# A change to a kernel

A Trainium2 kernel in raw Bass. Each change is traced through the code before it is run; then its result is given, and at the end why.

## The inputs

From the reference program:

~~~python
kernel_name = 'mk_decoder_postln_d1_seqx_r8_5469e0'
~~~

The reference program's inputs, by name, type and shape:

~~~text
x: float32 [16, 64, 512]
ctx_4096: float32 [16, 64, 512]
L0_attn_Wq: float32 [512, 512]
L0_attn_Wk: float32 [512, 128]
L0_attn_Wv: float32 [512, 128]
L0_attn_Wo: float32 [512, 512]
L0_xattn_Wq: float32 [512, 64]
L0_xattn_Wkv: float32 [1024, 64]
L0_xattn_Wout: float32 [64, 512]
L0_xattn_b_out: float32 [64]
L0_xattn_g: float32 [1, 64, 1]
L0_ffn_gate_w: float32 [16, 512]
L0_ffn_bias: float32 [16]
L0_ffn_Wg: float32 [16, 256, 512]
L0_ffn_Wu: float32 [16, 256, 512]
L0_ffn_Wd: float32 [16, 512, 256]
L0_ffn_Sg: float32 [256, 512]
L0_ffn_Su: float32 [256, 512]
L0_ffn_Sd: float32 [512, 256]
~~~

## The kernel

This version passes the check below. Parts that the changes do not touch are left out, as marked.

~~~python
from contextlib import ExitStack
import concourse.bass as bass
import concourse.mybir as mybir
import numpy as np
F32, F16, BF16, U32 = mybir.dt.float32, mybir.dt.float16, mybir.dt.bfloat16, mybir.dt.uint32
ALU = mybir.AluOpType
ACT = mybir.ActivationFunctionType
AX = mybir.AxisListType
B, S, H = 16, 64, 512
PAIRS = B // 2
HC = H // 128
NHQ, NHKV, D = 32, 8, 16
# ... lines 13 to 15 left out
E, TOPK, I = 16, 4, 256
EPS = 1e-5
WS = 64.0
NEG = -1e30
LANES, SUBS = 96, 2
BLOCK = LANES * SUBS
BLOCKS = -(-((B * S * TOPK + E * (BLOCK - 1)) // BLOCK) // 2) * 2
TILES = SUBS * BLOCKS
LEAST = -(-B * S * TOPK // (2 * BLOCK))
SEL_STEP, PAIRS_STEP, ROWS_STEP, TABLES_STEP = 9, 23, 27, 36
WEXP = 2 * I * HC + H * I // 128
# ... lines 27 to 30 left out
def decoder_layer(nc, d):
    ctx = ExitStack()
    with ctx:
        def sb(name, shape, dt=F32):
            return ctx.enter_context(nc.sbuf_tensor(name, shape, dt))
        pairs_stack = ExitStack()
        def sb_pairs(name, shape, dt=F32):
            return pairs_stack.enter_context(nc.sbuf_tensor(name, shape, dt))
        def sem(name):
            return ctx.enter_context(nc.semaphore(name))
# ... lines 41 to 43 left out
        xres = sb("xres", [128, PAIRS, H])
# ... lines 45 to 48 left out
        before = sb("before", [128, E, E])
# ... lines 50 to 104 left out
        qsum = sb_pairs("qsum", [128, 8, XH])
        qrec = sb_pairs("qrec", [128, 8, XH])
        q_e = sb_pairs("q_e", [128, 2, H])
# ... lines 108 to 114 stand in the diff
        osq = sb_pairs("osq", [128, H])
        ort = sb_pairs("ort", [128, H])
        y2 = sb_pairs("y2", [128, H])
        st2 = sb_pairs("st2", [128, 6])
        mv2 = sb_pairs("mv2", [128, 2])
        ln2 = sb_pairs("ln2", [128, 1])
        rstd2 = sb_pairs("rstd2", [128, 1])
# ... lines 122 to 128 stand in the diff
        px = ctx.enter_context(nc.psum_tensor("px", [128, 1024], F32))
        pgu = pk[:].rearrange("p (i c) -> p i c", i=2)
        py = px[:].rearrange("p (i c) -> p i c", i=2)
        pzt = pf[:, 0:256]
        s_const, s_wraw, s_wqkv, s_wh, s_wl = (sem(n) for n in ("s_const", "s_wraw", "s_wqkv", "s_wh", "s_wl"))
        s_setv, s_setp, s_seta = sem("s_setv"), sem("s_setp"), sem("s_seta")
        s_ld_xt, s_ld_x, s_ld_c, s_ld_ct = (sem(n) for n in ("s_ld_xt", "s_ld_x", "s_ld_c", "s_ld_ct"))
        s_xh, s_xl, s_qkv, s_rope, s_vbd = (sem(n) for n in ("s_xh", "s_xl", "s_qkv", "s_rope", "s_vbd"))
        s_qkt, s_qts, s_kbd, s_sc = (sem(n) for n in ("s_qkt", "s_qts", "s_kbd", "s_sc"))
        s_amax, s_asub, s_aexp, s_asum, s_arec = (sem(n) for n in ("s_amax", "s_asub", "s_aexp", "s_asum", "s_arec"))
        s_anorm, s_pt, s_pts, s_pv, s_ot, s_wo = (sem(n) for n in ("s_anorm", "s_pt", "s_pts", "s_pv", "s_ot", "s_wo"))
        s_ln1, s_rs1 = sem("s_ln1"), sem("s_rs1")
        s_ch, s_cl, s_x1h, s_x1l = (sem(n) for n in ("s_ch", "s_cl", "s_x1h", "s_x1l"))
        s_kmm, s_kmax, s_kexp, s_ktr, s_kts = (sem(n) for n in ("s_kmm", "s_kmax", "s_kexp", "s_ktr", "s_kts"))
        s_kx, s_kxs, s_m, s_krec, s_mts = (sem(n) for n in ("s_kx", "s_kxs", "s_m", "s_krec", "s_mts"))
        s_qmm, s_qmax, s_qsub, s_qexp, s_qsum, s_qrec = (sem(n) for n in ("s_qmm", "s_qmax", "s_qsub", "s_qexp", "s_qsum", "s_qrec"))
        s_qnorm, s_qtr, s_xq = (sem(n) for n in ("s_qnorm", "s_qtr", "s_xq"))
        s_fin, s_oc, s_osq, s_var, s_vln, s_rst = (sem(n) for n in ("s_fin", "s_oc", "s_osq", "s_var", "s_vln", "s_rst"))
# ... lines 147 to 158 stand in the diff
            iteration(1, True, True, True)
            with eng.Fori(2, PAIRS - 1) as j:
                iteration(j, True, True, True)
# ... lines 162 to 176 left out
        with nc.Block() as block:
            @block.sync
            def _(sp):
                def load_xt(j):
                    if due(j):
                        sp.wait_ge(s_xl, j)
                    sp.dma_start(xt_st[:], d["xt"][bass.ds(j, 1)].rearrange("o p c t -> (o p) c t")).then_inc(s_ld_xt, 16)
                def load_x(j):
                    if due(4 * j - 3):
                        sp.wait_ge(s_ln1, 4 * j - 3)
                    sp.dma_start(x_st[:], d["x"][bass.ds(j, 1)].rearrange("o p h -> (o p) h")).then_inc(s_ld_x, 16)
# ... lines 188 to 202 left out
                def store_x2(j):
                    sp.wait_ge(s_x2st, j + 1)
                    if due(16 * j):
                        sp.wait_ge(s_x2w, 16 * j)
                    sp.dma_start(x2_rows[bass.ds(128 * j, 128)], xres[:, bass.ds(j, 1), :].rearrange("p o h -> p (o h)")).then_inc(s_x2w, 16)
                sp.dma_start(w_in[:], d["wqkv"]).then_inc(s_wqkv, 16)
                load_xt(0)
                for name, tile in CONSTS:
                    sp.dma_start(tile[:], d[name]).then_inc(s_const, 16)
                for name, tile in RAW:
                    sp.dma_start(tile[:], d[name]).then_inc(s_wraw, 16)
                load_c(0)
                load_x(0)
                load_xt(1)
                iteration(0, 1)
                iteration(1, 1)
# ... lines 219 to 226 stand in the diff
                store_x2(PAIRS - 3)
# ... lines 228 to 234 stand in the diff
                    pe.wait_ge(s_xh, j + 1)
                    pe.wait_ge(s_xl, j + 1)
# ... lines 237 to 441 left out
            def _(act):
# ... lines 443 to 551 left out
                def score_out(j):
                    act.wait_ge(s_gate, j + 1)
                    act.activation(score[:, bass.ds(j, 1), :].rearrange("p o e -> p (o e)"), pf[:, 0:E], ACT.Copy,
                                   scale=-1 / WS).then_inc(s_score, 1)
# ... lines 556 to 633 left out
            def _(dve):
# ... lines 635 to 731 left out
                def norm2(j):
# ... lines 733 to 735 left out
                    dve.tensor_scalar(x2_st[:], y2[:], mv2[:, 0:1], rstd2[:], ALU.subtract, ALU.mult).then_inc(s_ln2, 1)
                def x2t_lo(j):
                    dve.wait_ge(s_xfh, j + 1)
                    dve.tensor_tensor(xf_l[:, bass.ds(j, 1)].rearrange("p o c t -> p (o c t)"), pf[:],
                                      xf_h[:, bass.ds(j, 1)].rearrange("p o c t -> p (o c t)"), ALU.subtract).then_inc(s_xfl, 1)
                def setup():
                    dve.wait_ge(s_const, 16 * len(CONSTS))
                    dve.tensor_copy(mask_q[:], mask_q_in).then_inc(s_setv, 1)
                    dve.tensor_copy(mask_k[:], mask_k_in).then_inc(s_setv, 1)
                    dve.wait_ge(s_wraw, 16 * len(RAW))
                    dve.tensor_reduce(bmean[:], xvec[:, 2:2 + XD], AX.X, ALU.add).then_inc(s_setv, 1)
                    dve.wait_ge(s_seta, SETA)
                    for raw, hi, lo in ((xw_in[:, 0, :], xwq_h[:], xwq_l[:]), (gw_in[:], gw_h[:], gw_l[:])):
                        dve.scalar_tensor_tensor(lo, raw, WS, hi, ALU.mult, ALU.subtract).then_inc(s_setv, 1)
                    dve.scalar_tensor_tensor(xwk_l[:], xw_in[:, 1, :], -1.0, xwk_h[:], ALU.mult, ALU.subtract).then_inc(s_setv, 1)
                def setup_values():
# ... lines 752 to 760 stand in the diff
                                          pmean[rows, :].unsqueeze(2).to_broadcast([64, XH, XD]), ALU.subtract).then_inc(s_setv, 1)
                def attention(j):
# ... lines 763 to 766 left out
                    dve.wait_ge(s_setv, SETM)
# ... lines 768 to 773 left out
                def iteration(j, attend, keys, prev):
                    for u in range(8):
# ... lines 776 to 806 left out
                            if u == 5:
                                a_total(j + 1, 1)
# ... lines 809 to 815 stand in the diff
                    dve.wait_ge(s_wh, c // 2 + 1)
                    dve.scalar_tensor_tensor(wqkv_l[:, c:c + 2, :], w_in[:, c:c + 2, :], WS, wqkv_h[:, c:c + 2, :],
                                             ALU.mult, ALU.subtract).then_inc(s_wl, 1)
                walk(dve, attention, iteration)
            @block.gpsimd
            def _(pool):
                def a_norm(j, b):
                    pool.wait_ge(s_arec, 2 * j + b + 1)
                    pool.tensor_tensor(prob[:, b], prob[:, b], arec[:, b, :].unsqueeze(2).to_broadcast([128, 16, S]),
                                       ALU.mult).then_inc(s_anorm, 1)
                def q_norm(j, u):
                    pool.wait_ge(s_qrec, 8 * j + u + 1)
                    q = q_e[:, u % 2, :].rearrange("p (h d) -> p h d", d=XD)
                    pool.tensor_tensor(q, q, qrec[:, u, :].unsqueeze(2).to_broadcast([128, XH, XD]),
                                       ALU.mult).then_inc(s_qnorm, 1)
                def keep_x2(j):
                    pool.wait_ge(s_ln2, 4 * j + 4)
                    pool.wait_ge(s_x2t, j + 1)
                    pool.tensor_copy(xres[:, bass.ds(j, 1), :].rearrange("p o h -> p (o h)"), x2_st[:]).then_inc(s_x2st, 1)
# ... lines 835 to 911 left out
        rstd3 = sb("rstd3", [128, PAIRS, 1])
        y3 = sb("y3", [128, 4, H])
        GUC = 2 * I * HC
        gu_raw = sb("gu_raw", [128, 2, GUC])
        dn_raw = sb("dn_raw", [128, 2, WEXP - GUC])
        sh_h = sb("sh_h", [128, WEXP], F16)
        sh_l = sb("sh_l", [128, WEXP], F16)
        tri = sb("tri", [128, 128], F16)
        count = sb("count", [128, 128])
        token = sb("token", [128, PAIRS])
# ... lines 922 to 935 left out
        wk = sb("wk", [128, PAIRS, TOPK])
        place = sb("place", [128, PAIRS, E])
# ... lines 938 to 954 stand in the diff
        ysb = sb("ysb", [128, 2 * SUBS, H])
        bg = sb("bg", [128, 2, BLOCK])
# ... lines 957 to 963 stand in the diff
        s_xt, s_gxh, s_gxl, s_guh, s_gul, s_dnh, s_dnl, s_stage, s_yo, s_add = (
            sem(n) for n in ("s_xt", "s_gxh", "s_gxl", "s_guh", "s_gul", "s_dnh", "s_dnl", "s_stage", "s_yo", "s_add"))
# ... lines 966 to 976 stand in the diff
        GU = [pk[:, 0:512], pk[:, 512:1024], px[:, 0:512], px[:, 512:1024]]
# ... lines 978 to 989 stand in the diff
                def load_gu(b, s):
                    e = sp.value_load(owner_i[0:1, bass.ds(b, 1)], min_val=0, max_val=E - 1)
                    sp.dma_start(gu_raw[:, s], d["wgu"][bass.ds(e * 128, 128)]).then_inc(s_ldgu[s], 16)
# ... lines 993 to 1002 stand in the diff
                            sp.wait_ge(s_gul, 4 * p + 2 * h + 4)
                            sp.sem_inc(s_passed_sp, 1)
                            load_gu(2 * p + h + 3, 1 - h)
                        if not last:
# ... lines 1007 to 1031 stand in the diff
                for sent in s_out:
                    sp.wait_ge(sent, 16 * (PAIRS // 4))
            @block.tensor
            def _(pe):
                def shared(tiles):
                    first, behind = tiles[0], tiles[-1] + 1
                    for i in range(first, behind + 2):
# ... lines 1039 to 1053 left out
                        if i >= first + 2:
                            pe.wait_ge(h_zl, i - 1)
                            if i >= 4:
                                pe.wait_ge(s_acc, i - 3)
                            for n, (x, w) in enumerate(((z_h, sh_h), (z_h, sh_l), (z_l, sh_h))):
                                for c in range(2):
# ... lines 1060 to 1066 stand in the diff
                    pe.matmul(pa[:, 16 * k:128], ones[:], sel[:, 0:PAIRS - k, :].rearrange("p i e -> p (i e)"),
                              start=False, stop=(k == PAIRS - 1))
                for k in range(PAIRS):
                    mm = pe.matmul(pa[:, 512:512 + E], ones[:], sel[:, k, :], start=(k == 0), stop=(k == PAIRS - 1))
                mm.then_inc(s_pos, 1)
                pe.wait_ge(s_shl, 3)
                shared(EARLY)
                for k in range(PAIRS * TOPK):
                    if k % (PAIRS * TOPK // 2) == 0:
# ... lines 1076 to 1082 stand in the diff
                    q = SUBS * h + sub
                    for c in range(HC):
                        mm = pe.transpose(XT[q % 2][:, LANES * c:LANES * c + LANES], xg[0:LANES, q, 128 * c:128 * c + 128],
                                          ident[0:LANES, 0:LANES])
                    mm.then_inc(s_xt, 1)
# ... lines 1088 to 1103 left out
                def pair(p, first, last):
                    for h in range(2):
                        pe.wait_ge(s_gxl, 2 * SUBS * p + SUBS * h + SUBS)
                        pe.wait_ge(s_gul, 4 * p + 2 * h + 2)
                        if not (first and h == 0):
                            pe.wait_ge(s_z, 2 * p + h)
                        gate_up(h)
                        for sub in range(SUBS):
                            if not (last and h == 1):
                                if h == 0:
                                    pe.wait_ge(s_ldx[SUBS + sub], 16 * p + 16)
                                else:
                                    pe.wait_ge(s_ldx[sub], 16 * p + 32)
                                pe.wait_ge(s_gxl, 2 * SUBS * p + SUBS * h + SUBS + sub - 1)
                                turn_x(1 - h, sub)
                        for sub in range(SUBS):
                            if not (first and h == 0):
                                if sub == 0:
                                    pe.wait_ge(s_zl, 2 * p + h)
                                    pe.wait_ge(s_dnl, 2 * p + h)
                                if not (first and h == 1 and sub < 2):
                                    pe.wait_ge(s_yo, 2 * SUBS * p + SUBS * h - SUBS + sub - 1)
                                project(1 - h, sub)
# ... lines 1127 to 1143 left out
                pe.wait_ge(s_yo, 2 * SUBS * n)
                shared(LATE)
            @block.scalar
            def _(act):
                act.wait_ge(s_route, 2)
                act.activation(score[:], score[:], ACT.Exp).then_inc(s_sco, 1)
                act.wait_ge(s_ldsh, 16)
                for lo, hi in SHARED:
                    act.activation(sh_h[:, lo:hi], sh_raw[:, lo:hi], ACT.Copy, scale=WS).then_inc(s_shh, 1)
                def shared(tiles):
                    first, behind = tiles[0], tiles[-1] + 1
                    for i in range(first, behind + 1):
                        if i < behind:
# ... lines 1157 to 1159 left out
                            act.activation(sg[:, i % 2, :], pgu[:, i % 2, 0:I], ACT.Silu, scale=1 / WS).then_inc(h_sg, 1)
                        if i > first:
                            act.wait_ge(h_zt, i)
                            if i >= 3:
                                act.wait_ge(h_y, i - 2)
                            act.activation(z_h[:, (i - 1) % 2].rearrange("p c t -> p (c t)"), pzt[:], ACT.Copy).then_inc(h_zh, 1)
# ... lines 1166 to 1173 stand in the diff
                def split_dn(s):
                    act.activation(w_h[:, s, GUC:WEXP], dn_raw[:, s], ACT.Copy, scale=WS).then_inc(s_dnh, 1)
                def split_x(h, sub):
                    act.activation(xg_h[:, h, :, LANES * sub:LANES * sub + LANES],
                                   XT[(SUBS * h + sub) % 2][:, 0:HC * LANES].rearrange("p (c t) -> p c t", c=HC), ACT.Copy).then_inc(s_gxh, 1)
                def out(h, sub):
                    q = SUBS * h + sub
                    act.activation(ysb[0:LANES, q], YB[q % 2][0:LANES], ACT.Copy, scale=1 / (WS * ZS)).then_inc(s_yo, 1)
                def pair(p, first, second, last):
                    for h in range(2):
                        if not (last and h == 1):
                            if h == 0:
                                act.wait_ge(s_ldgu[1], 16 * p + 16)
                            else:
                                act.wait_ge(s_ldgu[0], 16 * p + 32)
                            if not (first and h == 0):
                                act.wait_ge(s_gu, 4 * p + 2 * h)
                            split_gu(1 - h, 0)
                            split_gu(1 - h, 1)
                        act.wait_ge(s_lddn[h], 16 * p + 16)
                        if not first:
                            act.wait_ge(s_y, 2 * SUBS * p + SUBS * h - SUBS)
                        split_dn(h)
                        act.wait_ge(s_gu, 4 * p + 2 * h + 1)
                        if not (first and h == 0):
                            act.wait_ge(s_z, 2 * p + h)
                        act.activation(bg[:], gate_t, ACT.Silu, scale=1 / WS).then_inc(s_sg, 1)
                        if not (last and h == 1):
                            for sub in range(SUBS):
                                act.wait_ge(s_xt, 2 * SUBS * p + SUBS * h + SUBS + sub + 1)
                                split_x(1 - h, sub)
                        act.wait_ge(s_z, 2 * p + h + 1)
                        act.activation(bz_h[:, h], bz[:], ACT.Copy).then_inc(s_zh, 1)
                        if not (first and h == 0):
                            for sub in range(SUBS):
                                act.wait_ge(s_y, 2 * SUBS * p + SUBS * h - SUBS + sub + 1)
                                if h == 1 and not first:
                                    act.wait_ge(s_sty[sub], 16 * p)
                                if h == 0 and not second:
                                    act.wait_ge(s_sty[SUBS + sub], 16 * p - 16)
                                out(1 - h, sub)
                act.wait_ge(s_route, PAIRS_STEP)
# ... lines 1216 to 1221 left out
                for sub in range(SUBS):
                    act.wait_ge(s_xt, sub + 1)
# ... lines 1224 to 1228 left out
                pair(n - 1, False, False, True)
                for sub in range(SUBS):
                    act.wait_ge(s_y, 2 * SUBS * n - SUBS + sub + 1)
                    act.wait_ge(s_sty[SUBS + sub], 16 * n - 16)
                    out(1, sub)
# ... lines 1234 to 1254 stand in the diff
                def step(ins):
                    nonlocal steps
                    ins.then_inc(s_route, 1)
                    steps += 1
                    dve.wait_ge(s_route, steps)
                choices = [128, PAIRS, TOPK, E]
                def route(part):
                    if part == 0:
# ... lines 1263 to 1269 left out
                        for i in range(PAIRS):
                            dve.wait_ge(s_max, i + 1)
# ... lines 1272 to 1278 stand in the diff
                        step(dve.tensor_tensor(sel[:], pick[:, :, 0, :], pick[:, :, 1, :], ALU.add))
                        assert steps == SEL_STEP
                    if part == 1:
                        step(dve.tensor_reduce(total[:], top[:, :, 0:TOPK], AX.X, ALU.add))
# ... lines 1283 to 1302 left out
                        assert steps == ROWS_STEP
                    if part == 2:
                        step(dve.scalar_tensor_tensor(place[:], begin[:].unsqueeze(1).to_broadcast([128, PAIRS, E]), float(BLOCK),
                                                      pa[:, 0:128].rearrange("p (i e) -> p i e", e=E), ALU.mult, ALU.add))
# ... lines 1307 to 1313 stand in the diff
                        step(dve.scalar_tensor_tensor(lane[:], tile_in[:], -float(LANES), slot[:], ALU.mult, ALU.add))
                    if part == 4:
                        n = PAIRS * TOPK
                        dve.tensor_tensor(at_tile[:], count_h[:, 0:TILES].unsqueeze(1).to_broadcast([128, n, TILES]),
                                          tile_in[:].rearrange("p i k -> p (i k)").unsqueeze(2).to_broadcast([128, n, TILES]),
                                          ALU.is_equal).then_inc(s_put, 1)
                    if part == 5:
                        for half in range(2):
                            a, b = PAIRS // 2 * half, PAIRS // 2 * (half + 1)
                            m = PAIRS // 2 * TOPK
                            dve.tensor_tensor(at_lane[:, TOPK * a:TOPK * b], count_h[:, 0:LANES].unsqueeze(1).to_broadcast([128, m, LANES]),
                                              lane[:, a:b].rearrange("p i k -> p (i k)").unsqueeze(2).to_broadcast([128, m, LANES]),
                                              ALU.is_equal).then_inc(s_put, 1)
                step(dve.memset(ones[:], 1.0))
                route(0)
                for c, (lo, hi) in enumerate(SHARED):
                    dve.wait_ge(s_shh, c + 1)
                    dve.scalar_tensor_tensor(sh_l[:, lo:hi], sh_raw[:, lo:hi], WS, sh_h[:, lo:hi],
                                             ALU.mult, ALU.subtract).then_inc(s_shl, 1)
                def shared(i, first, behind):
                    if i < behind:
# ... lines 1335 to 1337 left out
                        dve.scalar_tensor_tensor(z[:, i % 2, :], pgu[:, i % 2, I:2 * I], ZS / WS, sg[:, i % 2, :],
                                                 ALU.mult, ALU.mult).then_inc(h_z, 1)
# ... lines 1340 to 1343 left out
                    if i >= first + 2:
                        dve.wait_ge(h_y, i - 1)
                        dve.scalar_tensor_tensor(xres[:, i - 2, :], py[:, i % 2, :], 1 / (WS * ZS), xres[:, i - 2, :],
                                                 ALU.mult, ALU.add).then_inc(s_acc, 1)
                route(1)
                for part in range(len(EARLY) + 2):
                    shared(part, 0, len(EARLY))
                    if part < 3:
                        route(2 + part)
# ... lines 1353 to 1361 stand in the diff
                                             ALU.mult, ALU.subtract).then_inc(s_gul, 1)
                def split_x(h, sub):
                    hi = xg_h[:, h, :, LANES * sub:LANES * sub + LANES]
# ... lines 1365 to 1373 stand in the diff
                        dve.wait_ge(s_dnh, 2 * p + h + 1)
                        dve.scalar_tensor_tensor(w_l[:, h, GUC:WEXP], dn_raw[:, h], WS, w_h[:, h, GUC:WEXP],
                                                 ALU.mult, ALU.subtract).then_inc(s_dnl, 1)
                        dve.wait_ge(s_sg, 2 * p + h + 1)
                        dve.wait_ge(s_gu, 4 * p + 2 * h + 2)
# ... lines 1379 to 1388 stand in the diff
                for piece in range(2):
                    dve.wait_ge(s_guh, piece + 1)
                    split_gu(0, piece)
# ... lines 1392 to 1460 stand in the diff
    cx = i["ctx_4096"].reshape(PAIRS, 128, H)
    wq = i["L0_attn_Wq"].reshape(H, NHKV, REP, D).transpose(0, 2, 1, 3).reshape(H, H)
    wo = i["L0_attn_Wo"].reshape(NHKV, REP, D, H).transpose(1, 0, 2, 3).reshape(REP, 128, H)
    wqkv = np.concatenate([wq, i["L0_attn_Wk"], i["L0_attn_Wv"]], 1)
# ... lines 1465 to 1475 left out
    wg, wu, wd = (np.concatenate([i["L0_ffn_S" + n][None], i["L0_ffn_W" + n]], 0) for n in "gud")
    gu = np.stack([wg, wu], 1).transpose(0, 3, 1, 2).reshape(E + 1, HC, 128, 2 * I).transpose(0, 2, 1, 3)
    down = wd.transpose(0, 2, 1).reshape(E + 1, I // 128, 128, H).transpose(0, 2, 1, 3)
    gu, down = gu.reshape(E + 1, 128, -1), down.reshape(E + 1, 128, -1)
# ... lines 1480 to 1487 stand in the diff
        "wqkv": c(wqkv.reshape(HC, 128, 768).transpose(1, 0, 2)), "wo": c(wo.transpose(1, 0, 2)),
        "xw": c(np.stack([dup(i["L0_xattn_Wq"].T), dup(xwkv[:H].T)], 1)),
        "wv": c(xwkv[H:].reshape(XH, XD, XD).transpose(1, 0, 2)),
        "wout": c(i["L0_xattn_Wout"].T.reshape(XH, XD, XD).transpose(1, 0, 2)),
# ... lines 1492 to 1509 left out
~~~

## The check

Each version is built for the chip and then run in the instruction-level simulator with its race detector on. The run must end, and the outputs must be finite and agree with the reference within bounds. A version can fail by a data race, a semaphore race, a deadlock, NaN or inf, wrong values, a read of memory that it has not written, or a refusal by the build. The simulator fills memory that was never written with NaN and refuses most reads of bytes that still belong to an earlier tile.

## Change 1, to the kernel above

~~~diff
--- before.py
+++ after.py
@@ -108,7 +108,6 @@
         x_q = sb_pairs("x_q", [128, 2, 4, H])
         mask_q_in = prob[:].rearrange("p b g m -> p (b g m)")[:, 0:128]
         mask_k_in = prob[:, 1, 0:NHKV, :]
-        zero = sb_pairs("zero", [128, H])
         w_in = k_t[:].rearrange("p b t c -> p (b t c)")[:, 0:HC * 768].rearrange("p (c n) -> p c n", c=HC)
         xw_in = x_q[:].rearrange("p b t c -> p (b t c)")[:, 0:2 * H].rearrange("p (c n) -> p c n", c=2)
         oc = sb_pairs("oc", [128, H])
@@ -122,7 +121,7 @@
         x2_st = sb_pairs("x2_st", [128, H])
         sh_raw = sh_raw_t[:]
         x2_rows = nc.dram_tensor("x2_rows", (B * S, H), F32, kind="Internal").ap()
-        y_rows = nc.dram_tensor("y_rows", (TILES * LANES, H), F32, kind="Internal").ap()
+        y_rows = nc.dram_tensor("y_rows", (B * S * TOPK, H), F32, kind="Internal").ap()
         pa = ctx.enter_context(nc.psum_tensor("pa", [128, 1536], F32))
         pf = ctx.enter_context(nc.psum_tensor("pf", [128, 512], F32))
         pk = ctx.enter_context(nc.psum_tensor("pk", [128, 1024], F32))
@@ -147,12 +146,12 @@
         s_ln2, s_rs2, s_x2st, s_x2t, s_xfh, s_xfl, s_gate, s_score = (
             sem(n) for n in ("s_ln2", "s_rs2", "s_x2st", "s_x2t", "s_xfh", "s_xfl", "s_gate", "s_score"))
         s_y2 = sem("s_y2")
-        s_zero, s_ldsh, s_x2w = sem("s_zero"), sem("s_ldsh"), sem("s_x2w")
+        s_ldsh, s_x2w = sem("s_ldsh"), sem("s_x2w")
         s_out = [sem(f"s_out{i}") for i in range(4)]
         s_route, s_gu, s_sg, s_z, s_zh, s_zl, s_y, s_acc = (
             sem(n) for n in ("s_route", "s_gu", "s_sg", "s_z", "s_zh", "s_zl", "s_y", "s_acc"))
         s_stat3, s_rs3, s_norm3 = sem("s_stat3"), sem("s_rs3"), sem("s_norm3")
-        SETA, SETV, SETM = 3, 15, 10
+        SETA, SETV, SETM = 3, 14, 9
         def walk(eng, attention, iteration):
             attention(0)
             iteration(0, True, True, False)
@@ -219,8 +218,6 @@
                 with sp.Fori(2, PAIRS - 2) as j:
                     iteration(j, 1)
                     store_x2(j - 2)
-                sp.dma_start(y_rows[2 * BLOCK * LEAST:].rearrange("(t p) h -> p t h", p=LANES),
-                             zero[0:LANES].unsqueeze(1).to_broadcast([LANES, TILES - 2 * SUBS * LEAST, H])).then_inc(s_zero, 16)
                 iteration(PAIRS - 2, 2)
                 store_x2(PAIRS - 4)
                 iteration(PAIRS - 1, 3)
@@ -228,7 +225,6 @@
                 sp.dma_start(sh_raw, d["wsh"]).then_inc(s_ldsh, 16)
                 store_x2(PAIRS - 2)
                 store_x2(PAIRS - 1)
-                sp.wait_ge(s_zero, 16)
             @block.tensor
             def _(pe):
                 def qkv(j):
@@ -752,9 +748,9 @@
                     dve.wait_ge(s_setp, 1)
                     dve.tensor_reduce(pmean[:], pf[:].rearrange("p (h o) -> p h o", o=XD), AX.X, ALU.add).then_inc(s_setv, 1)
                     dve.scalar_tensor_tensor(bc[:], bmean[:], -1 / XD, xvec[:, 0:1], ALU.mult, ALU.add).then_inc(s_setv, 1)
-                    dve.wait_ge(s_setv, 11)
+                    dve.wait_ge(s_setv, 10)
                     dve.tensor_scalar(pmean[:], pmean[:], 1 / XD, None, ALU.mult).then_inc(s_setv, 1)
-                    dve.wait_ge(s_setv, 13)
+                    dve.wait_ge(s_setv, 12)
                     for b in range(2):
                         rows = slice(64 * b, 64 * b + 64)
                         dve.tensor_tensor(pbd[rows, :, b, :], pf[rows, :].rearrange("p (h o) -> p h o", o=XD),
@@ -809,7 +805,6 @@
                         if prev and u == 5:
                             norm2_stats(j - 1)
                 dve.memset(vbd[:], 0.0).then_inc(s_setv, 1)
-                dve.memset(zero[:], 0.0).then_inc(s_setv, 1)
                 dve.memset(pbd[:], 0.0).then_inc(s_setv, 1)
                 dve.memset(eps[:], EPS).then_inc(s_setv, 1)
                 for c in range(0, HC, 2):
@@ -938,17 +933,21 @@
         slot = sb("slot", [128, PAIRS, TOPK])
         tile_in = sb("tile_in", [128, PAIRS, TOPK])
         lane = sb("lane", [128, PAIRS, TOPK])
-        slot_i = sb("slot_i", [128, PAIRS * TOPK], U32)
+        vacant = sb("vacant", [128, TILES])
+        order = sb("order", [128, TOPK])
         at_lane = sb("at_lane", [128, PAIRS * TOPK, LANES], F16)
         at_tile = sb("at_tile", [128, PAIRS * TOPK, TILES], F16)
+        at_pair = sb("at_pair", [128, PAIRS * TOPK, 2, TILES], F16)
         neg = sb("neg", [128, PAIRS, 1])
         owner = sb("owner", [128, BLOCKS, E])
         earlier = sb("earlier", [128, E, E])
         row_f = sb("row_f", [128, BLOCKS])
         ids = sb("ids", [128, TILES], U32)
+        ids_y = sb("ids_y", [128, TILES], U32)
         owner_f = sb("owner_f", [128, BLOCKS])
         owner_i = sb("owner_i", [128, BLOCKS], mybir.dt.int32)
         at_x = sb("at_x", [128, 2 * SUBS], U32)
+        at_y = sb("at_y", [128, 2 * SUBS], U32)
         xg = sb("xg", [128, 2 * SUBS, H])
         xg_h = sb("xg_h", [128, 2, HC, BLOCK], F16)
         xg_l = sb("xg_l", [128, 2, HC, BLOCK], F16)
@@ -957,7 +956,7 @@
         bz = sb("bz", [128, 2, BLOCK])
         bz_h = sb("bz_h", [128, 2, 2, BLOCK], F16)
         bz_l = sb("bz_l", [128, 2, 2, BLOCK], F16)
-        yg = sb("yg", [128, 8, H])
+        y_at = sb("y_at", [128, 3, TOPK * H])
         s_tab, s_sco, s_shh, s_shl, s_pos, s_ids = (
             sem(n) for n in ("s_tab", "s_sco", "s_shh", "s_shl", "s_pos", "s_ids"))
         h_gu, h_sg, h_z, h_zt, h_zh, h_zl, h_y = (sem(n) for n in ("h_gu", "h_sg", "h_z", "h_zt", "h_zh", "h_zl", "h_y"))
@@ -966,11 +965,12 @@
         s_ldgu, s_lddn = ([sem(f"{n}{i}") for i in range(2)] for n in ("s_ldgu", "s_lddn"))
         s_ldx, s_sty = ([sem(f"{n}{i}") for i in range(2 * SUBS)] for n in ("s_ldx", "s_sty"))
         s_neg = sem("s_neg")
+        s_xz, s_stage_y, s_kth = sem("s_xz"), sem("s_stage_y"), sem("s_kth")
         s_max, s_put, s_put_act = (sem(n) for n in ("s_max", "s_put", "s_put_act"))
         s_passed, s_passed_sp = sem("s_passed"), sem("s_passed_sp")
         s_yg = [sem(f"s_yg{i}") for i in range(8)]
         EARLY, LATE = range(0, PAIRS // 2), range(PAIRS // 2, PAIRS)
-        LATE_SLOTS = ((4, 5, 6), (7,), (8,), (9,))
+        LATE_SLOTS = ((4, 5, 6, 7), (8, 9), (), ())
         SHARED = [(1024 * c, 1024 * (c + 1)) for c in range(3)]
         PIECES = [(0, GUC // 2), (GUC // 2, GUC)]
         XT = [pa[:, 0:512], pa[:, 512:1024]]
@@ -978,12 +978,14 @@
         gate_t = pk[:].rearrange("p (i c) -> p i c", i=2)[:, :, 0:BLOCK]
         up_t = px[:].rearrange("p (i c) -> p i c", i=2)[:, :, 0:BLOCK]
         YB = [pf[:], pa[:, 1024:1536]]
+        YT = [gu_raw[:, 0], gu_raw[:, 1], dn_raw[:].rearrange("p s c -> p (s c)"), xg[:].rearrange("p q h -> p (q h)")]
+        YT += [ysb[:].rearrange("p q h -> p (q h)")] + [y_at[:, i] for i in range(3)]
         def pairs_of_blocks(eng):
             return eng.value_load(pairs_i[0:1, 0:1], min_val=0, max_val=BLOCKS // 2 - LEAST) + LEAST
         with nc.Block() as block:
             @block.sync
             def _(sp):
-                for name, tile in (("tri", tri), ("count", count), ("token", token)):
+                for name, tile in (("tri", tri), ("count", count), ("token", token), ("order", order)):
                     sp.dma_start(tile[:], d[name]).then_inc(s_tab, 16)
                 sp.wait_ge(s_route, ROWS_STEP)
                 n = pairs_of_blocks(sp)
@@ -993,10 +995,7 @@
                 def load_dn(b, s):
                     e = sp.value_load(owner_i[0:1, bass.ds(b, 1)], min_val=0, max_val=E - 1)
                     sp.dma_start(dn_raw[:, s], d["wdn"][bass.ds(e * 128, 128)]).then_inc(s_lddn[s], 16)
-                def store(p, q):
-                    sp.wait_ge(s_yo, 2 * SUBS * p + q + 1)
-                    sp.dma_start(y_rows[bass.ds(2 * BLOCK * p + LANES * q, LANES)], ysb[0:LANES, q]).then_inc(s_sty[q], 16)
-                def pair(p, first, behind):
+                def pair(p, behind):
                     last = behind == 1
                     for h in range(2):
                         if not (last or behind == 2 and h == 1):
@@ -1007,25 +1006,20 @@
                             sp.wait_ge(s_dnl, 2 * p + h + 1)
                             sp.sem_inc(s_passed_sp, 1)
                             load_dn(2 * p + h + 2, h)
-                        if h == 0 and not first:
-                            for q in (SUBS, SUBS + 1):
-                                store(p - 1, q)
-                        if h == 1:
-                            for q in (0, 1):
-                                store(p, q)
                 load_gu(0, 0)
                 load_dn(0, 0)
                 load_gu(1, 1)
                 load_dn(1, 1)
                 sp.wait_ge(s_gul, 2)
                 load_gu(2, 0)
-                pair(0, True, 0)
-                with sp.Fori(1, n - 2) as p:
-                    pair(p, False, 0)
-                pair(n - 2, False, 2)
-                pair(n - 1, False, 1)
-                for q in (SUBS, SUBS + 1):
-                    store(n - 1, q)
+                with sp.Fori(0, n - 2) as p:
+                    pair(p, 0)
+                pair(n - 2, 2)
+                pair(n - 1, 1)
+                for sent in s_sty:
+                    sp.wait_ge(sent, 16 * n)
+                for t in range(PAIRS):
+                    sp.dma_start(YT[t], y_rows[128 * TOPK * t:128 * TOPK * (t + 1)].rearrange("(p k) h -> p (k h)", k=TOPK)).then_inc(s_yg[t], 16)
                 for i in range(PAIRS):
                     sp.wait_ge(s_norm3, i + 1)
                     sp.dma_start(d["out"][i], y3[:, i % 4]).then_inc(s_out[i % 4], 16)
@@ -1060,7 +1054,7 @@
                                     mm = pe.matmul(py[:, i % 2, :], x[:, i % 2, c, :], w[:, 2048 + 512 * c:2560 + 512 * c],
                                                    start=(n == 0 and c == 0), stop=(n == 2 and c == 1))
                             mm.then_inc(h_y, 1)
-                pe.wait_ge(s_tab, 48)
+                pe.wait_ge(s_tab, 64)
                 pe.wait_ge(s_route, SEL_STEP)
                 pe.matmul(pa[:, 0:128], tri[:], sel[:].rearrange("p i e -> p (i e)"), start=True, stop=False)
                 for k in range(1, PAIRS):
@@ -1076,7 +1070,9 @@
                         pe.wait_ge(s_put, 2 + k // (PAIRS * TOPK // 2))
                     if k % TOPK == 0:
                         pe.wait_ge(s_put_act, k // TOPK + 1)
-                    mm = pe.matmul(pa[0:LANES, 1024:1024 + TILES], at_lane[:, k, :], at_tile[:, k, :],
+                    if k == 0:
+                        pe.wait_ge(s_kth, PAIRS)
+                    mm = pe.matmul(pa[0:LANES, 1024:1024 + 2 * TILES], at_lane[:, k, :], at_pair[:, k].rearrange("p i t -> p (i t)"),
                                    start=(k == 0), stop=(k == PAIRS * TOPK - 1))
                 mm.then_inc(s_ids, 1)
                 def turn_x(h, sub):
@@ -1166,8 +1162,8 @@
                 shared(EARLY)
                 act.wait_ge(s_put, 1)
                 for i in range(PAIRS):
-                    part = at_tile[:, TOPK * i:TOPK * i + TOPK].rearrange("p k t -> p (k t)")
-                    act.activation(part, part, ACT.Copy, scale=token[:, i:i + 1]).then_inc(s_put_act, 1)
+                    act.activation(at_pair[:, TOPK * i:TOPK * i + TOPK, 0, :], at_tile[:, TOPK * i:TOPK * i + TOPK], ACT.Copy,
+                                   scale=token[:, i:i + 1]).then_inc(s_put_act, 1)
                 def split_gu(s, piece):
                     lo, hi = PIECES[piece]
                     act.activation(w_h[:, s, lo:hi], gu_raw[:, s, lo:hi], ACT.Copy, scale=WS).then_inc(s_guh, 1)
@@ -1234,21 +1230,20 @@
                 shared(LATE)
                 act.preload_act_table_set("natural_log_exp_and_others")
                 def roots3(t):
-                    act.wait_ge(s_stat3, t // 2 * 4 + 3 + t % 2)
+                    act.wait_ge(s_stat3, 2 * t + 2)
                     act.activation(ln3[:, t, :], mv3[:, t, 1:2], ACT.Ln, bias=eps[:]).then_inc(s_rs3, 1)
                     act.wait_ge(s_rs3, 2 * t + 1)
                     act.activation(rstd3[:, t, :], ln3[:, t, :], ACT.Exp, scale=-0.5).then_inc(s_rs3, 1)
-                for t in range(4):
+                def norm3(t):
+                    act.wait_ge(s_neg, t + 1)
+                    if t >= 4:
+                        act.wait_ge(s_out[t % 4], 16)
+                    act.activation(y3[:, t % 4], xres[:, t, :], ACT.Identity, bias=neg[:, t], scale=rstd3[:, t, :]).then_inc(s_norm3, 1)
+                for t in range(PAIRS):
                     roots3(t)
-                for i in range(PAIRS // 2):
-                    for t in (2 * i, 2 * i + 1):
-                        if i >= 2:
-                            roots3(t)
-                    for t in (2 * i, 2 * i + 1):
-                        act.wait_ge(s_neg, t + 1)
-                        if t >= 4:
-                            act.wait_ge(s_out[t % 4], 16)
-                        act.activation(y3[:, t % 4], xres[:, t, :], ACT.Identity, bias=neg[:, t], scale=rstd3[:, t, :]).then_inc(s_norm3, 1)
+                    if t >= 1:
+                        norm3(t - 1)
+                norm3(PAIRS - 1)
             @block.vector
             def _(dve):
                 steps = 0
@@ -1272,7 +1267,7 @@
                             dve.max_index(top_e[:, i], top[:, i], sig[:, i]).then_inc(s_max, 1)
                         dve.wait_ge(s_max, 2 * PAIRS)
                         step(dve.tensor_copy(top_f[:], top_e[:]))
-                        dve.wait_ge(s_tab, 48)
+                        dve.wait_ge(s_tab, 64)
                         step(dve.tensor_tensor(mask[:], top_f[:, :, 0:TOPK].unsqueeze(3).to_broadcast(choices),
                                                count[:, 0:E].unsqueeze(1).unsqueeze(2).to_broadcast(choices), ALU.is_equal))
                         step(dve.tensor_tensor(pick[:, :, 0:2, :], mask[:, :, 0:2, :], mask[:, :, 2:4, :], ALU.add))
@@ -1307,7 +1302,6 @@
                         step(dve.tensor_tensor(pick[:], mask[:], place[:].unsqueeze(2).to_broadcast(choices), ALU.mult))
                         step(dve.tensor_reduce(slot[:], pick[:], AX.X, ALU.add))
                     if part == 3:
-                        step(dve.tensor_scalar(slot_i[:].rearrange("p (i k) -> p i k", k=TOPK), slot[:], 0.0, None, ALU.add))
                         step(dve.tensor_scalar(tile_in[:], slot[:], 1.0 / LANES, 0.5 / LANES - 0.5, ALU.mult, ALU.add))
                         step(dve.tensor_scalar(tile_in[:], tile_in[:], ROUND, None, ALU.add))
                         step(dve.tensor_scalar(tile_in[:], tile_in[:], -ROUND, None, ALU.add))
@@ -1353,9 +1347,13 @@
                     if part == 4:
                         route(5)
                 dve.wait_ge(s_ids, 1)
-                assert steps == TABLES_STEP - 1
-                step(dve.tensor_copy(ids[0:LANES], pa[0:LANES, 1024:1024 + TILES]))
+                assert steps == TABLES_STEP - 2
+                step(dve.tensor_scalar(vacant[0:LANES], pa[0:LANES, 1024:1024 + TILES], 0.0, 2.0 * B * S, ALU.is_equal, ALU.mult))
+                step(dve.scalar_tensor_tensor(ids[0:LANES], pa[0:LANES, 1024:1024 + TILES], -1.0, vacant[0:LANES], ALU.add, ALU.add))
                 assert steps == TABLES_STEP
+                dve.tensor_copy(at_x[0:LANES], ids[0:LANES, 0:2 * SUBS]).then_inc(s_stage, 1)
+                step(dve.scalar_tensor_tensor(ids_y[0:LANES], ids[0:LANES], float(TOPK), pa[0:LANES, 1024 + TILES:1024 + 2 * TILES],
+                                              ALU.mult, ALU.add))
                 def split_gu(s, piece):
                     lo, hi = PIECES[piece]
                     dve.scalar_tensor_tensor(w_l[:, s, lo:hi], gu_raw[:, s, lo:hi], WS, w_h[:, s, lo:hi],
@@ -1365,9 +1363,14 @@
                     dve.tensor_tensor(xg_l[:, h, :, LANES * sub:LANES * sub + LANES],
                                       XT[(SUBS * h + sub) % 2][:, 0:HC * LANES].rearrange("p (c t) -> p c t", c=HC),
                                       hi, ALU.subtract).then_inc(s_gxl, 1)
-                def pair(p, first, last):
+                def stage_x(h, b):
+                    dve.tensor_copy(at_x[0:LANES, SUBS * h:SUBS * h + SUBS], ids[0:LANES, bass.ds(SUBS * b, SUBS)]).then_inc(s_stage, 1)
+                def stage_y(h, b):
+                    dve.tensor_copy(at_y[0:LANES, SUBS * h:SUBS * h + SUBS], ids_y[0:LANES, bass.ds(SUBS * b, SUBS)]).then_inc(s_stage_y, 1)
+                def pair(p, first, second, last):
                     for h in range(2):
-                        if not (last and h == 1):
+                        b = 2 * p + h
+                        if not (last == 2 and h == 1):
                             for piece in range(2):
                                 dve.wait_ge(s_guh, 4 * p + 2 * h + piece + 3)
                                 split_gu(1 - h, piece)
@@ -1379,10 +1382,17 @@
                         if not (first and h == 0):
                             dve.wait_ge(s_zl, 2 * p + h)
                         dve.scalar_tensor_tensor(bz[:], up_t, ZS / WS, bg[:], ALU.mult, ALU.mult).then_inc(s_z, 1)
-                        if not (last and h == 1):
+                        if not (last == 2 and h == 1):
                             for sub in range(SUBS):
                                 dve.wait_ge(s_gxh, 2 * SUBS * p + SUBS * h + SUBS + sub + 1)
                                 split_x(1 - h, sub)
+                            if not (last == 2 or last == 1 and h == 1):
+                                stage_x(1 - h, b + 3)
+                        if not (first and h == 0):
+                            if not first and not (second and h == 0):
+                                for sub in range(SUBS):
+                                    dve.wait_ge(s_sty[SUBS * (1 - h) + sub], 16 * (p - 1 + h))
+                            stage_y(1 - h, b - 1)
                         dve.wait_ge(s_zh, 2 * p + h + 1)
                         dve.tensor_tensor(bz_l[:, h], bz[:], bz_h[:, h], ALU.subtract).then_inc(s_zl, 1)
                 n = pairs_of_blocks(dve)
@@ -1392,69 +1402,92 @@
                 for sub in range(SUBS):
                     dve.wait_ge(s_gxh, sub + 1)
                     split_x(0, sub)
-                pair(0, True, False)
-                with dve.Fori(1, n - 1) as p:
-                    pair(p, False, False)
-                pair(n - 1, False, True)
+                stage_x(0, 2)
+                pair(0, True, False, 0)
+                pair(1, False, True, 0)
+                with dve.Fori(2, n - 2) as p:
+                    pair(p, False, False, 0)
+                pair(n - 2, False, False, 1)
+                pair(n - 1, False, False, 2)
+                for sub in range(SUBS):
+                    dve.wait_ge(s_sty[SUBS + sub], 16 * n - 16)
+                stage_y(1, 2 * n - 1)
                 def centre3(t):
                     dve.wait_ge(s_rs3, 2 * t + 2)
                     dve.tensor_scalar(neg[:, t], mv3[:, t, 0:1], rstd3[:, t, :], -1.0, ALU.mult, ALU.mult).then_inc(s_neg, 1)
                 for i in range(PAIRS // 2):
                     for late in LATE_SLOTS[i]:
                         shared(late, len(EARLY), PAIRS)
-                    if i == 2:
-                        for t in range(4):
-                            centre3(t)
+                    for t in (2 * i, 2 * i + 1):
+                        dve.wait_ge(s_yg[t], 16)
+                        dve.wait_ge(s_acc, t + 1)
                     for k in range(TOPK):
-                        if i == 3 and k == 2:
-                            centre3(4)
-                            centre3(5)
                         for t in (2 * i, 2 * i + 1):
                             m = 8 * i + 2 * k + t % 2
-                            dve.wait_ge(s_yg[m % 8], 16 * i + 16)
-                            if k == 0:
-                                dve.wait_ge(s_acc, t + 1)
-                            else:
+                            if k:
                                 dve.wait_ge(s_add, m - 1)
-                            dve.scalar_tensor_tensor(xres[:, t, :], yg[:, m % 8], wk[:, t, k:k + 1], xres[:, t, :],
+                            dve.scalar_tensor_tensor(xres[:, t, :], YT[t][:, H * k:H * k + H], wk[:, t, k:k + 1], xres[:, t, :],
                                                      ALU.mult, ALU.add).then_inc(s_add, 1)
                     for t in (2 * i, 2 * i + 1):
                         dve.wait_ge(s_add, 8 * i + 7 + t % 2)
                         dve.bn_stats(st3[:, t, :], xres[:, t, :]).then_inc(s_stat3, 1)
-                    for t in (2 * i, 2 * i + 1):
-                        dve.wait_ge(s_stat3, 4 * i + 1 + t % 2)
+                        dve.wait_ge(s_stat3, 2 * t + 1)
                         dve.bn_aggr(mv3[:, t, :], st3[:, t, :]).then_inc(s_stat3, 1)
-                centre3(6)
-                centre3(7)
+                    if i:
+                        centre3(2 * i - 2)
+                        centre3(2 * i - 1)
+                centre3(PAIRS - 2)
+                centre3(PAIRS - 1)
             @block.gpsimd
             def _(pool):
-                def load_x(t, q, count):
-                    pool.tensor_copy(at_x[0:LANES, q:q + 1], ids[0:LANES, bass.ds(t, 1)]).then_inc(s_stage, 1)
-                    pool.wait_ge(s_stage, count + 1)
+                def load_x(q):
+                    pool.indirect_dma_start(xg[0:LANES, q], None, x2_rows,
+                                            bass.IndirectOffsetOnAxis(ap=at_x[0:LANES, q:q + 1], axis=0),
+                                            bounds_check=B * S - 1, oob_is_err=False).then_inc(s_ldx[q], 16)
+                def put_y(b, h, sub):
+                    q = SUBS * h + sub
+                    pool.wait_ge(s_yo, SUBS * b + sub + 1)
                     pool.sem_inc(s_passed, 1)
-                    pool.indirect_dma_start(xg[0:LANES, q], None, x2_rows,
-                                            bass.IndirectOffsetOnAxis(ap=at_x[0:LANES, q:q + 1], axis=0)).then_inc(s_ldx[q], 16)
+                    pool.indirect_dma_start(y_rows, bass.IndirectOffsetOnAxis(ap=at_y[0:LANES, q:q + 1], axis=0),
+                                            ysb[0:LANES, q], None, bounds_check=B * S * TOPK - 1, oob_is_err=False).then_inc(s_sty[q], 16)
+                def pair(p, first, last):
+                    for h in range(2):
+                        b = 2 * p + h
+                        if not (last == 2 or last == 1 and h == 1):
+                            pool.wait_ge(s_xt, SUBS * b + 2 * SUBS)
+                            pool.wait_ge(s_stage, b + 3)
+                            pool.sem_inc(s_passed, 1)
+                            for sub in range(SUBS):
+                                load_x(SUBS * (1 - h) + sub)
+                        if not (first and h == 0):
+                            pool.wait_ge(s_stage_y, b)
+                            for sub in range(SUBS):
+                                put_y(b - 1, 1 - h, sub)
+                pool.memset(xg[:], 0.0).then_inc(s_xz, 1)
+                pool.wait_ge(s_put, 1)
+                for i in range(PAIRS):
+                    pool.tensor_tensor(at_pair[:, TOPK * i:TOPK * i + TOPK, 1, :], at_tile[:, TOPK * i:TOPK * i + TOPK],
+                                       order[:].unsqueeze(2).to_broadcast([128, TOPK, TILES]), ALU.mult).then_inc(s_kth, 1)
+                pool.wait_ge(s_xz, 1)
                 pool.wait_ge(s_x2w, 16 * PAIRS)
-                pool.wait_ge(s_route, TABLES_STEP)
-                for t in range(2 * SUBS):
-                    load_x(t, t, t)
+                pool.wait_ge(s_stage, 1)
+                pool.sem_inc(s_passed, 1)
+                for q in range(2 * SUBS):
+                    load_x(q)
+                pool.wait_ge(s_xt, SUBS)
+                pool.wait_ge(s_stage, 2)
+                pool.sem_inc(s_passed, 1)
+                for sub in range(SUBS):
+                    load_x(sub)
                 n = pairs_of_blocks(pool)
-                with pool.Fori(0, n - 1) as p:
-                    for h in range(2):
-                        pool.wait_ge(s_xt, 2 * SUBS * p + SUBS * h + SUBS)
-                        pool.sem_inc(s_passed, 1)
-                        for sub in range(SUBS):
-                            t = 2 * SUBS * p + SUBS * h + 2 * SUBS + sub
-                            load_x(t, SUBS * h + sub, t)
-                for sent in s_sty:
-                    pool.wait_ge(sent, 16 * n)
-                    pool.sem_inc(s_passed, 1)
-                for m in range(PAIRS * TOPK):
-                    c = TOPK * (m // 8 * 2 + m % 2) + m % 8 // 2
-                    if m >= 8:
-                        pool.wait_ge(s_add, m - 7)
-                    pool.indirect_dma_start(yg[:, m % 8], None, y_rows,
-                                            bass.IndirectOffsetOnAxis(ap=slot_i[:, c:c + 1], axis=0)).then_inc(s_yg[m % 8], 16)
+                pair(0, True, 0)
+                with pool.Fori(1, n - 2) as p:
+                    pair(p, False, 0)
+                pair(n - 2, False, 1)
+                pair(n - 1, False, 2)
+                pool.wait_ge(s_stage_y, 2 * n)
+                for sub in range(SUBS):
+                    put_y(2 * n - 1, 1, sub)
 def layouts(i):
     c = np.ascontiguousarray
     x = i["x"].reshape(PAIRS, 128, H)
@@ -1480,8 +1513,9 @@
     return {
         "wgu": c(gu[1:].reshape(E * 128, -1)), "wdn": c(down[1:].reshape(E * 128, -1)), "wsh": c(np.concatenate([gu[0], down[0]], 1)),
         "tri": np.triu(np.ones((128, 128), np.float16), 1),
+        "order": c(np.broadcast_to(np.arange(TOPK, dtype=np.float32), (128, TOPK))),
         "count": c(np.broadcast_to(np.arange(128, dtype=np.float32), (128, 128))),
-        "token": c(np.arange(B * S, dtype=np.float32).reshape(PAIRS, 128).T),
+        "token": c(np.arange(1, B * S + 1, dtype=np.float32).reshape(PAIRS, 128).T),
         "before": c(np.broadcast_to(np.tril(np.ones((E, E), np.float32), -1), (128, E, E))),
         "x": c(x), "xt": c(x.reshape(PAIRS, 128, HC, 128).transpose(0, 3, 2, 1)),
         "ctx": c(cx), "ctxt": c(cx.reshape(PAIRS, 128, 4, 128).transpose(0, 3, 2, 1)),
~~~

### Trace

1. The diff, hunk by hunk.
 - `zero`, its memset, its DMA, `s_zero` and the closing `sp.wait_ge(s_zero, 16)` go. `SETV` and `SETM` become 14 and 9, and the two `s_setv` waits become 10 and 12.
 - `y_rows` becomes 4096 rows, token-major.
 - `slot_i` and `yg` go. `vacant`, `order`, `at_pair`, `ids_y`, `at_y`, `y_at`, `YT`, `s_xz`, `s_stage_y` and `s_kth` come. `LATE_SLOTS` changes.
 - SP: `store` goes, `pair` is peeled differently, waits on `s_sty` and eight `YT` loads come.
 - PE: `s_tab` 64, `s_kth`, and a matmul 2*TILES wide in `pa` bank 2.
 - ACT: writes `at_pair` half 0; tail `roots3`/`norm3` reordered.
 - DVE: `vacant`/`ids`/`ids_y`, `stage_x`, `stage_y`, the combine and the statistics.
 - Pool: memset of `xg`, half 1 of `at_pair`, bounded gathers, scatters `put_y`.
 - Host: `order` added, `token` starts at 1.

2. Setup counts. The memsets of `vbd`, `pbd`, `eps` give 3, the two masks 5, `bmean` 6, two `lo` 8, `xwk_l` 9 = SETM. `pmean` is 10, `bc` 11, and the wait of 10 covers `pmean`. The scaling is 12, the wait of 12 covers it, and two `pbd` writes give 14 = SETV. Literal `s_setv` waits in omitted lines, if any, cannot be checked.

3. Sizes. BLOCK = 192; 7152 // 192 = 37, so BLOCKS = 38 and TILES = 76. LEAST = 11, so n is 11 to 19. `at_pair` takes 9728 bytes per partition and `y_at` 24576, against 16384 for `yg` gone. Net growth is about 18 KiB; the total cannot be formed from the printed lines.

4. Tables. Are all of `at_pair` written before the matmul? ACT writes `[.., 0, :]` for 8 groups under `s_put_act`; Pool writes `[.., 1, :]` for 8 under `s_kth`, and PE waits `s_kth` PAIRS. Pool reads `order` after `s_put` 1, which DVE raises after its own `s_tab` 64 wait, so the load has landed. The output is 152 fp32 columns from 1024, inside one bank. Values up to 1024 are exact in F16.

5. Decoding. A vacant lane reads 0, `vacant` is 2048, and `ids` is 0 - 1 + 2048 = 2047, past bound 1023. A token t gives t. `ids_y` is 4t + k, at most 4095; vacant gives 8188, past 4095. Each VectorE instruction has one PSUM input, within the limit of one that the Trainium skill gives on its PSUM page. Each dependent step waits through `step`. Steps: one removed in part 3, so 34 before, and 36 after `ids`, as asserted. `ids_y` is step 37.

6. Could PE overwrite `pa` bank 2 before `ids_y` reads it? The first `project` to `YB[1]` is in pair 0, h = 1, after `s_zl` 1, which DVE raises after waiting on step 37. Closed. `turn_x` uses banks 0 and 1.

7. `at_x` reuse. `s_stage` is 1 for blocks 0 and 1, 2 for block 2, and b + 3 after `stage_x(1 - h, b + 3)`. Pool waits `s_stage` b + 3, matching. The rewrite follows `s_gxh` for both subs of block b + 1, which follows `s_xt`, which follows `s_ldx` of that slot; the gather reading the old indices is complete. `xg` is free because Pool waits `s_xt` 2b + 4, transposes through block b + 1. The last load is block 2n - 1, at b = 2n - 4; the `last` flags stop both engines there. PE's 16p + 16 and 16p + 32 still match.

8. Skipped rows. What do vacant rows of `xg` hold? `pool.memset(xg[:], 0.0)` with `s_xz` waited before the gathers makes them zero, later finite stale rows. They feed independent lanes, and their results are dropped by the bound. No NaN follows. Partitions 96 to 127 are never transposed.

9. `at_y` and `ysb`. `stage_y(1 - h, b - 1)` reuses the slot of block b - 3. For h = 0 that is the (p - 1)th use, wait 16(p - 1); for h = 1 the pth, wait 16p. Pair 0, and pair 1 with h = 0, have no earlier use; pair 1 h = 1 waits 16. The final one waits 16n - 16 for block 2n - 3. `s_stage_y` is b when block b - 1 is staged; Pool waits b, and finally 2n. ACT's `out` waits on the same `s_sty` counts before overwriting `ysb`. At most one DMA per semaphore is in flight, which the DMA page asks.

10. Does a cycle arise? DVE block b waits for scatter b - 3. Pool issues it in block b - 2, needing transposes of b - 1, stages made by DVE in block b - 2, and `s_yo` of b - 3, raised by ACT in block b - 2. Everything lies two blocks back. PE's transpose of b + 1 needs a gather that Pool issued in block b - 2, ahead of that scatter. No cycle.

11. Overlapping scatters: two or more may be in flight on `y_rows`. Do they name the same row? Each valid slot holds one (token, k), so rows 4t + k are distinct, and all 4096 get written. A detector that counted each scatter as touching the whole tensor would object; the code does not settle that, so it stays a residual risk.

12. `YT`. SP waits 16n on all four `s_sty`, after which every row has landed. Those scatters follow final `s_yo`, hence the last ACT and DVE reads of `gu_raw` and `dn_raw` and the last PE reads of `xg`; `ysb` is covered by the scatter's own completion. Shapes: 2048 values for each of two `gu_raw`, `dn_raw`, `xg`, `ysb`, three `y_at`, eight in all. Row 512t + 4p + k lands at partition p, column 512k, which is what `YT[t][:, H * k:H * k + H]` reads with `wk[:, t, k:k + 1]`.

13. SP's own loop. Pairs 0 to n - 3 in the loop with `behind` 0, then n - 2 and n - 1; the weight loads and waits are unchanged.

14. Tail. `shared(4..9)` runs in order by i = 1, so `s_acc` reaches 8 before t = 4. For k > 0 the wait m - 1 covers update m - 2 of the same t. The last update of t gives 8i + 7 + t % 2. `bn_stats` makes 2t + 1 and `bn_aggr` 2t + 2, matching `roots3`. ACT order is roots 0, roots 1, norm 0, roots 2, norm 1. DVE's `centre3(0)` and `(1)` need only roots 0 and 1; `centre3(3)` needs roots 3, which needs norm 1, which needs only `centre3(1)`. Finally roots 7 precedes norm 6. No cycle. `y3` reuse waits `s_out`.

15. Weighing. No certain fault was found. The riskiest new access is the scatter into `y_rows` with several in flight; distinct 4t + k indices and `sp.wait_ge(sent, 16 * n)` close it. Unseen SBUF totals and the detector's treatment of scatters are what remains. The forecast is a pass.

Verdict before the run: it passes the check (chance of passing: 75 in 100).

### Result

The version passed the check. It also gave the right result on a Trainium2 chip.

## Why change 1 passed

A near version failed with a data race:

~~~text
RaceCondition: Single-core race (core 0)
WRITE(at_y) without proper synchronization with prior op READ(at_y) that updates s_sty0 to 16, but this WRITE only waited on s_sty0 >= 0.
Prior Instruction I-5523 :  PL DMACopy out=[dt.float32@y_rows_set:[[512, 4096], [1, 512]]] in=[dt.float32@ysb_set:[[2048, 96], [1, 512]], dt.uint32@at_y_set:[[4, 96], [1, 1]], R[Pool_val_4095_5521]] queue=qPoolDynamic mode=Copy oob_is_err=False cce_op=AluOpType.bypass single_packet=False ant_dge_precooked=False  update:S[s_sty0]+=16 update:S[s_sent]++1
[cut]
~~~

From that version to this one (the hunks that bear on the fault; one other is left out):

~~~diff
--- before.py
+++ after.py
@@ -1371,8 +1371,4 @@
                     for h in range(2):
                         b = 2 * p + h
-                        if not (first and h == 0):
-                            if not first and not (second and h == 0):
-                                dve.wait_ge(s_sent, SUBS * b - 2 * SUBS)
-                            stage_y(1 - h, b - 1)
                         if not (last == 2 and h == 1):
                             for piece in range(2):
@@ -1393,4 +1389,9 @@
                             if not (last == 2 or last == 1 and h == 1):
                                 stage_x(1 - h, b + 3)
+                        if not (first and h == 0):
+                            if not first and not (second and h == 0):
+                                for sub in range(SUBS):
+                                    dve.wait_ge(s_sty[SUBS * (1 - h) + sub], 16 * (p - 1 + h))
+                            stage_y(1 - h, b - 1)
                         dve.wait_ge(s_zh, 2 * p + h + 1)
                         dve.tensor_tensor(bz_l[:, h], bz[:], bz_h[:, h], ALU.subtract).then_inc(s_zl, 1)
@@ -1409,5 +1410,6 @@
                 pair(n - 2, False, False, 1)
                 pair(n - 1, False, False, 2)
-                dve.wait_ge(s_sent, 2 * SUBS * n - 2 * SUBS)
+                for sub in range(SUBS):
+                    dve.wait_ge(s_sty[SUBS + sub], 16 * n - 16)
                 stage_y(1, 2 * n - 1)
                 def centre3(t):
@@ -1448,6 +1450,5 @@
                     pool.sem_inc(s_passed, 1)
                     pool.indirect_dma_start(y_rows, bass.IndirectOffsetOnAxis(ap=at_y[0:LANES, q:q + 1], axis=0),
-                                            ysb[0:LANES, q], None, bounds_check=B * S * TOPK - 1, oob_is_err=False,
-                                            engine_sem=s_sent).then_inc(s_sty[q], 16)
+                                            ysb[0:LANES, q], None, bounds_check=B * S * TOPK - 1, oob_is_err=False).then_inc(s_sty[q], 16)
                 def pair(p, first, last):
                     for h in range(2):
~~~

The easiest break is the reuse of `at_y`. `stage_y(1 - h, b - 1)` overwrites indices that the scatter of block b - 3 read. The line that keeps it right is `dve.wait_ge(s_sty[SUBS * (1 - h) + sub], 16 * (p - 1 + h))`. For h = 0 the slot's last user is block 2p - 3, its use number p - 1; for h = 1 it is block 2p - 2, use number p. The final `16 * n - 16` covers block 2n - 3.

The near version waited on `s_sent` instead, passed to the scatter as `engine_sem=s_sent`. Its message names a write of `at_y` against the scatter I-5523, which reads `at_y_set` and updates both `s_sty0` and `s_sent`. The write "only waited on s_sty0 >= 0". So the rule, from the message, is that the detector orders a DMA's read of its index operand by the DMA's completion semaphore, not by `s_sent`. The DMA page agrees that the full increment of 16 is what shows completion.

`s_sent` likely marks the end of Pool's own work on the DMA. Whether that would free the indices on a chip is not run. The diff also moves `stage_y` later in the block, likely to soften the stronger wait; not run.

The trace in hindsight. The forecast was right. Step 9 decided it: it recounted 16(p - 1), 16p and 16n - 16 against the slot's earlier uses, and these are the waits the near version lacked. Step 10 rightly found no cycle through the new wait. The result settles step 11's doubt for the detector: scatters into `y_rows` whose output is printed as all 4096 rows raised no race. It also settles step 3's unformed SBUF total, since the build accepted it. Step 2 left open literal `s_setv` waits in omitted lines; the pass shows no fault there. Step 14's `s_acc` count relies on a `shared` body partly left out.

To carry over. When an index tile of an indirect DMA is rewritten in rotation, check that the writer waits on that slot's DMA completion semaphore at 16 times the count of earlier uses, or on something that follows such a wait (as `at_x` does through `s_gxh`, `s_xt` and `s_ldx`), and not only on a semaphore that the issuing engine raises.
